# AdaLN block: phase-memory mixing, then top-2 expert feed-forward

A Trainium2 kernel in raw Bass, and a series of changes to it. Each change is traced through the code, then its result is given.

The kernel handles 4 batches of 1024 tokens in windows of 512, so every engine runs eight window bodies, with batch 0 of each time window unrolled and the other batches in a `Fori` loop. In each body the sync engine loads `xa` and `xr`, the tensor engine transposes and projects through PSUM, the scalar engine makes the sines and cosines, and the vector and gpsimd engines form products and running sums. Work for a window is finished late: its output projection is completed, and its second normalisation and router logits are computed, during the next body, or after the bodies for the last window. After the windows the tokens are gathered into expert blocks, run through four-stage pipelined `step` functions, gathered back and added to the stored residual. Ordering comes from hand-written semaphores whose awaited counts are computed from the window, unit or block index.

## The inputs

The reference program's inputs, by name, type and shape:

~~~text
L0_attn_x: float32 [4, 1024, 256]
L0_attn_Wk: float32 [256, 1024]
L0_attn_Wv: float32 [256, 1024]
L0_attn_Wo: float32 [1024, 256]
L0_attn_gate: float32 [16, 2]
L0_attn_freqs: float32 [16, 64]
L0_ffn_router_w: float32 [256, 16]
L0_ffn_gate_w: float32 [16, 256, 256]
L0_ffn_up_w: float32 [16, 256, 256]
L0_ffn_down_w: float32 [16, 256, 256]
L0_c: float32 [4, 256]
L0_wmod: float32 [256, 1536]
~~~

## The kernel

This version passes the check below. Parts that the changes do not touch are left out, as marked.

~~~python
import concourse.bass as bass
from concourse import mybir
from contextlib import ExitStack
import math
import numpy as np
def adaln_block(nc, x, wk_d, wv_d, wo_d, gate_d, freqs_d, router_d, egate_d, eup_d, edown_d, c_d, wmod_d, out):
    fp32, i32, bf16 = mybir.dt.float32, mybir.dt.int32, mybir.dt.bfloat16
    ALU, ACT, AX = mybir.AluOpType, mybir.ActivationFunctionType, mybir.AxisListType
    ds = bass.ds
    B, T, D = x.shape
    P = 128
    H, HD = freqs_d.shape
    CH = H * HD
    CB = CH // P
    WIN = 512
    NW = T // WIN
    Q = WIN // P
    KT = D // P
    NG = NW * B
    NU = NG * CB
    N = B * T
    NT = N // P
    TB = T // P
    E = router_d.shape[1]
    EH = egate_d.shape[2]
    TOPK = 2
    CAP = max(1, math.ceil(N * TOPK / E * 1.25))
    NBLK = -(-(N * TOPK // P + E) // 4) * 4
    assert KT == 2 and EH == 2 * P and NBLK <= P and NG == 8 and CB % 2 == 0
    PHASE = 10.0
    TWO_PI = 2.0 * math.pi
    TURN = float(np.nextafter(np.float32(TWO_PI), np.float32(0)))
    HALF_PI = float(np.float32(math.pi / 2))
    PI = float(np.nextafter(np.float32(math.pi), np.float32(0)))
    MAGIC = 12582912.0
    C1 = 6.28125
    C2 = float(np.float32(TWO_PI - C1))
    EPS = 1e-5
    NEG = -3.0e38
    x_v = x.rearrange("b (n p) d -> p (b n) d", p=P)
    out_v = out.rearrange("b (n p) d -> p (b n) d", p=P)
    x2_d = nc.dram_tensor("x2_scratch", (N, D), fp32, kind="Internal").ap()
    h2_d = nc.dram_tensor("h2_scratch", (N, D), fp32, kind="Internal").ap()
    y_d = nc.dram_tensor("y_scratch", (NBLK * P, D), fp32, kind="Internal").ap()
# ... lines 45 to 48 left out
    with ctx:
        def sb(name, shape, dt=fp32):
            return ctx.enter_context(nc.sbuf_tensor(name, shape, dt))
        def sem(name):
            return ctx.enter_context(nc.semaphore(name))
        egu = sb("egu", [P, E * KT * 2 * EH])
        egu_v = egu[:, :].rearrange("p (e k n) -> p e k n", e=E, k=KT)
        LATE = 4
# ... lines 57 to 105 left out
        NE = NT * E
# ... lines 107 to 157 left out
        ps = ctx.enter_context(nc.psum_tensor("ps", [P, 8, 512], fp32))
        U, V, WO, TP, MISC = 0, 2, 4, 6, 7
        def S(names):
            return [sem(n) for n in names.split()]
# ... lines 162 to 187 left out
        def wait(eng, s, n):
            if not (isinstance(n, int) and n <= 0):
                eng.wait_ge(s, n)
        def apart(eng, n):
            if not isinstance(n, int):
                if eng is nc.vector:
                    nc.vector.memset(spare[:, 0:1], 0.0)
                else:
                    nc.scalar.activation(spare[:, 2:3], one[:, 0:1], ACT.Copy)
        def bodies(eng, body):
            for w in range(NW):
                body(w, 0, w - 1 if w else None, B - 1)
                with eng.Fori(1, B) as b:
                    body(w, b, w, b - 1)
        @block.sync
        def _(sp):
            sp.dma_start(cT[:, 0, :], c_d[:, 0:P].rearrange("b p -> p b"), allow_slow_non_contiguous=True).then_inc(c_in, 16)
            sp.dma_start(cT[:, 1, :], c_d[:, P:2 * P].rearrange("b p -> p b"), allow_slow_non_contiguous=True).then_inc(c_in, 16)
            sp.dma_start(wmod, wmod_d.rearrange("(k p) n -> p k n", p=P)).then_inc(wmod_in, 16)
            def body(w, b, wp, bp):
                g = w * B + b
                wait(sp, tp1_done, KT * g)
                sp.dma_start(xa[:, :, :], x_v[:, ds(b * TB + w * Q, Q), :]).then_inc(xa_in, 16)
                if isinstance(b, int) and w == 0:
                    sp.dma_start(wk[:, :, :], wk_d.rearrange("(k p) n -> p k n", p=P)).then_inc(wk_in, 16)
                    sp.dma_start(wv[:, :, :], wv_d.rearrange("(k p) n -> p k n", p=P)).then_inc(wv_in, 16)
                    for hh in range(P // HD):
                        sp.dma_start(gcol[hh * HD:(hh + 1) * HD, :, :],
                                     gate_d.rearrange("(c h) g -> h c g", h=P // HD)[hh, :, :].partition_broadcast(HD)
                                     ).then_inc(small_in, 16)
                        sp.dma_start(fcol[hh * HD:(hh + 1) * HD, :],
                                     freqs_d.rearrange("(c h) d -> h d c", h=P // HD)[hh, :, :],
                                     allow_slow_non_contiguous=True).then_inc(small_in, 16)
                    sp.dma_start(rw[:, :, :], router_d.rearrange("(k p) n -> p k n", p=P)).then_inc(small_in, 16)
                    sp.dma_start(wo[:, :, :], wo_d.rearrange("(c p) n -> p c n", p=P)).then_inc(wo_in, 16)
                    for e in range(E - LATE):
                        for half, src in enumerate((egate_d, eup_d)):
                            sp.dma_start(egu_v[:, e, :, half * EH:(half + 1) * EH],
                                         src[e, :, :].rearrange("(k p) n -> p k n", p=P)).then_inc(egu_in, 16)
                if wp is not None:
                    wait(sp, x2_done, g)
                    sp.dma_start(x2_v[:, ds(bp * TB + wp * Q, Q), :], xr[:, :, :]).then_inc(x2_out, 16)
                    wait(sp, h2_done, g)
                    sp.dma_start(h2_v[:, ds(bp * TB + wp * Q, Q), :], h2[:, :, :]).then_inc(h2_out, 16)
                    wait(sp, x2_out, 16 * g)
                    wait(sp, h2_out, 16 * g)
                sp.dma_start(xr[:, :, :], x_v[:, ds(b * TB + w * Q, Q), :]).then_inc(xr_in, 16)
            bodies(sp, body)
            sp.wait_ge(x2_done, NG)
            sp.dma_start(x2_v[:, ds((B - 1) * TB + (NW - 1) * Q, Q), :], xr[:, :, :]).then_inc(x2_out, 16)
            sp.wait_ge(h2_done, NG)
            sp.dma_start(h2_v[:, ds((B - 1) * TB + (NW - 1) * Q, Q), :], h2[:, :, :]).then_inc(h2_out, 16)
            sp.wait_ge(pair_done, NU)
            sp.wait_ge(fpos_done, NU)
            for e in range(E - LATE, E):
                for half, src in enumerate((egate_d, eup_d)):
                    sp.dma_start(egu_v[:, e, :, half * EH:(half + 1) * EH],
                                 src[e, :, :].rearrange("(k p) n -> p k n", p=P)).then_inc(elate_in, 16)
            for e in range(0, E, 4):
                sp.dma_start(edn_v[:, e:e + 4, :, :],
                             edown_d[e:e + 4, :, :].rearrange("e (k p) n -> p e k n", p=P)).then_inc(elate_in, 16)
            with sp.Fori(0, NBLK // 4) as i:
                for s in range(4):
                    sp.wait_ge(by_copied, i * 4 + s + 1)
                    sp.dma_start(y_v[:, ds(i * 4 + s, 1), :], ysb[:, s:s + 1, :]).then_inc(ystor[s], 16)
            sp.wait_ge(x2_out, 16 * NG)
            def last_sums(i, first):
                for s in range(4):
                    if not first:
                        sp.wait_ge(ostor[s], i * 16)
                    sp.dma_start(xf[:, s:s + 1, :], x2_v[:, ds(i * 4 + s, 1), :]).then_inc(xf_in[s], 16)
                for s in range(4):
                    sp.wait_ge(csum_done, i * 4 + s + 1)
                    sp.dma_start(out_v[:, ds(i * 4 + s, 1), :], xf[:, s:s + 1, :]).then_inc(ostor[s], 16)
            last_sums(0, True)
            with sp.Fori(1, NT // 4) as i:
                last_sums(i, False)
            for s in range(4):
                sp.wait_ge(ostor[s], 16 * (NT // 4))
        @block.tensor
        def _(pe):
            pe.wait_ge(silu_done, 1)
            pe.wait_ge(wmod_in, 16)
            for j in range(2 * KT):
                for k in range(KT):
                    last = nc.tensor.matmul(ps[:, MISC, j * B:(j + 1) * B], wmod[:, k, j * P:(j + 1) * P], csT[:, k, :],
# ... lines 274 to 276 left out
            for b in range(B):
                pair = U if b % 2 == 0 else V
                if b >= 2:
                    pe.wait_ge(modr_copied, b - 1)
# ... lines 281 to 288 left out
            def project_out(u, cb):
                wait(pe, mixed_done, u + 1)
                for q in range(Q):
                    last = nc.tensor.matmul(ps[:, WO + q // 2, (q % 2) * D:(q % 2 + 1) * D],
                                            o_t[:, cb % 2, q * P:(q + 1) * P], wo[:, cb, :],
                                            start=(cb == 0 and q % 2 == 0), stop=(cb == CB - 1), skip_group_check=True)
                last.then_inc(wo_done, 1)
            def transposes(src, k, done):
                for q in range(Q):
                    last = nc.tensor.transpose(ps[:, TP, q * P:(q + 1) * P], src[:, q, k * P:(k + 1) * P], ident[:, :])
                last.then_inc(done, 1)
            def router(g):
                wait(pe, h2_done, g + 1)
                for k in range(KT):
                    if k == 0:
                        wait(pe, hT_done, KT * (g + 2) if not isinstance(g, int) or g < NG - 1 else KT * NG)
                    else:
                        wait(pe, h2T_done, KT * g + 1)
                    transposes(h2, k, tp2_done)
                wait(pe, h2T_done, KT * (g + 1))
                for q in range(Q):
                    for k in range(KT):
                        last = nc.tensor.matmul(ps[:, MISC, q * E:(q + 1) * E], h2T[:, k, q * P:(q + 1) * P], rw[:, k, :],
                                                start=(k == 0), stop=(k == KT - 1))
                last.then_inc(lg_done, 1)
            def body(w, b, wp, bp):
                g = w * B + b
                u0 = g * CB
                wait(pe, xn_done, g + 1)
                for k in range(KT):
                    if k:
                        wait(pe, hT_done, KT * g + k)
                    transposes(xa, k, tp1_done)
                wait(pe, hT_done, KT * (g + 1))
                if isinstance(b, int) and w == 0:
                    pe.wait_ge(wk_scaled, 1)
                    pe.wait_ge(wv_in, 16)
                    pe.wait_ge(wo_in, 16)
                    pe.wait_ge(modr_copied, B)
                for cb in range(CB):
                    u = u0 + cb
                    wait(pe, r_done, u - 1)
                    for k in range(KT):
                        last = nc.tensor.matmul(ps[:, U + cb % 2, :], wk[:, k, cb * P:(cb + 1) * P], hT[:, k, :],
                                                start=(k == 0), stop=(k == KT - 1))
                    last.then_inc(k_done, 1)
                    wait(pe, vcopy_done, u - 1)
                    for k in range(KT):
                        last = nc.tensor.matmul(ps[:, V + cb % 2, :], wv[:, k, cb * P:(cb + 1) * P], hT[:, k, :],
                                                start=(k == 0), stop=(k == KT - 1))
                    last.then_inc(v_done, 1)
                    lag = 3
                    if wp is not None or cb >= lag:
                        if cb == lag:
                            wait(pe, wo_read, g)
                        project_out(u - lag, (cb - lag) % CB)
                    if cb == 5 and wp is not None:
                        router(g - 1)
# ... lines 347 to 355 left out
            last.then_inc(rt_rank, 1)
            def map_four(i, first):
                for s in range(4):
                    pe.wait_ge(hot_done, i * 4 + s + 1)
                    nc.tensor.matmul(ps[:, MISC, 0:P], pos_hot[:, s, :], blk_hot[:, s, :], start=(first and s == 0),
                                     stop=True, skip_group_check=True).then_inc(map_mm, 1)
            map_four(0, True)
            with pe.Fori(1, NT // 2) as i:
# ... lines 364 to 367 left out
            pe.wait_ge(elate_in, 16 * (2 * LATE + 4))
            def step(j, s, lo=0, hi=3):
                if lo <= 0 <= hi:
                    pe.wait_ge(gath[s % 4], 16 * (j // 4 + 1) if isinstance(j, int) else 16 * ((j - s % 4) // 4) + 16)
                    wait(pe, bxT_done, j - 1)
                    for k in range(KT):
                        last = nc.tensor.transpose(ps[:, 0 + s % 2, k * P:(k + 1) * P], xg[:, s % 4, k * P:(k + 1) * P], ident[:, :])
                    last.then_inc(bt_done, 1)
                if lo <= 1 <= hi:
                    e = pe.value_load(eblki[0:1, ds(j - 1, 1)], min_val=0, max_val=E - 1)
                    wait(pe, bxT_done, j)
                    wait(pe, bhid_done, j - 2)
                    for k in range(KT):
                        last = nc.tensor.matmul(ps[:, 2 + (s - 1) % 2, :], xgT[:, k, (s - 1) % 4, :], egu_v[:, ds(e, 1), k, :],
                                                start=(k == 0), stop=(k == KT - 1))
                    last.then_inc(bgu_done, 1)
                if lo <= 2 <= hi:
                    wait(pe, bhid_done, j - 1)
                    wait(pe, bhT_done, j - 3)
                    for k in range(KT):
                        last = nc.tensor.transpose(ps[:, 4 + s % 2, k * P:(k + 1) * P], hid[:, s % 2, k * P:(k + 1) * P], ident[:, :])
                    last.then_inc(bht_done, 1)
                if lo <= 3 <= hi:
                    e = pe.value_load(eblki[0:1, ds(j - 3, 1)], min_val=0, max_val=E - 1)
                    wait(pe, bhT_done, j - 2)
                    wait(pe, by_copied, j - 4)
                    for k in range(KT):
                        last = nc.tensor.matmul(ps[:, 6 + (s - 3) % 2, 0:D], hidT[:, k, (s - 3) % 4, :], edn_v[:, ds(e, 1), k, :],
                                                start=(k == 0), stop=(k == KT - 1))
                    last.then_inc(by_done, 1)
            for j in range(8):
                step(j, j % 4, 0, j)
            with pe.Fori(2, NBLK // 4) as i:
                for s in range(4):
                    step(i * 4 + s, s)
            for j in range(3):
                step(NBLK + j, j, j + 1, 3)
        @block.scalar
        def _(act):
            act.wait_ge(c_in, 32)
            act.activation(csT[:, :, :], cT[:, :, :], ACT.Silu).then_inc(silu_done, 1)
            for b in range(B):
                act.wait_ge(modr_mm, b + 1)
                pair = U if b % 2 == 0 else V
                act.activation(modr[:, b, :, :].rearrange("p s d -> p (s d)"),
                               ps[:, pair:pair + 2, :].rearrange("p a n -> p (a n)"), ACT.Copy).then_inc(modr_copied, 1)
            act.wait_ge(small_in, 80)
            act.wait_ge(modc_done, 1)
            act.wait_ge(iota_done, 1)
            def copy_h2T(g):
                for k in range(KT):
                    wait(act, tp2_done, KT * g + k + 1)
                    act.activation(h2T[:, k, :], ps[:, TP, :], ACT.Copy).then_inc(h2T_done, 1)
            def body(w, b, wp, bp):
                g = w * B + b
                u0 = g * CB
                tables = isinstance(b, int)
                for k in range(KT):
                    wait(act, tp1_done, KT * g + k + 1)
                    wait(act, v_done, u0)
                    apart(act, b)
                    act.activation(hT[:, k, :], ps[:, TP, :], ACT.Identity, scale=modc[:, KT + k, ds(b, 1)],
                                   bias=modc[:, k, ds(b, 1)]).then_inc(hT_done, 1)
                for cb in range(CB):
                    u = u0 + cb
                    s = cb % 2
                    if tables:
                        m = w * CB + cb
                        wait(act, tab_done, m)
                        act.activation(phi[:, :], trow[:, w * WIN:(w + 1) * WIN], ACT.Copy,
                                       scale=fcol[:, cb:cb + 1]).then_inc(phi_done, 1)
                        act.wait_ge(phi_done, m + 1)
                        act.activation(nphi[:, :], phi[:, :], ACT.Copy, scale=1.0 / TWO_PI, bias=MAGIC).then_inc(nphi_mid, 1)
                        act.wait_ge(nphi_mid, m + 1)
                        act.activation(nphi[:, :], nphi[:, :], ACT.Copy, bias=-MAGIC).then_inc(nphi_done, 1)
                    wait(act, k_done, u + 1)
                    wait(act, r_done, u)
                    act.activation(t_t[:, :], ps[:, U + s, :], ACT.Copy, bias=MAGIC).then_inc(t_done, 1)
                    wait(act, v_done, u + 1)
                    wait(act, dpos_done, u - 1)
                    wait(act, dassoc_done, u - 1)
                    wait(act, trig_done, u)
                    act.activation(vg[:, s, 0, :], ps[:, V + s, :], ACT.Copy, scale=gcol[:, cb, 0:1])
                    lb, lc = (b, cb - 1) if cb else (bp, CB - 1)
                    if w == 0 and (cb or wp is not None):
                        act.activation(tcarry[:, ds(lb, 1), lc, :].rearrange("p a r -> p r a"),
                                       trig[:, 1 - s, :, WIN:WIN + 1], ACT.Copy)
                    if w == 1 and tables and cb == 0:
                        act.activation(tcarry[:, B - 1:B, CB - 1, :].rearrange("p a r -> p r a"),
                                       trig[:, 1 - s, :, WIN:WIN + 1], ACT.Copy)
                    act.activation(vg[:, s, 1, :], ps[:, V + s, :], ACT.Copy, scale=gcol[:, cb, 1:2]).then_inc(vcopy_done, 1)
                    if tables:
                        wait(act, phir_done, m + 1)
                        act.activation(nphi[:, :], phi[:, :], ACT.Abs).then_inc(phia_done, 1)
                        wait(act, fpos_done, u - CB + 1 if w else 0)
                        act.activation(tab[:, cb, 1, :], phi[:, :], ACT.Sin)
                        act.wait_ge(phia_done, m + 1)
                        act.activation(tab[:, cb, 0, :], nphi[:, :], ACT.Sin, scale=-1.0, bias=HALF_PI).then_inc(tab_done, 1)
                    wait(act, r_done, u + 1)
                    wait(act, fassoc_done, u - 1)
                    act.activation(a_t[:, :], r_t[:, :], ACT.Abs).then_inc(abs_done, 1)
                    act.activation(trig[:, s, 1, 1:WIN + 1], r_t[:, :], ACT.Sin, scale=-TURN)
                    act.activation(trig[:, s, :, 0:1], tcarry[:, ds(b, 1), cb, :].rearrange("p a r -> p r a"),
                                   ACT.Copy)
                    act.wait_ge(abs_done, u + 1)
                    act.activation(trig[:, s, 0, 1:WIN + 1], a_t[:, :], ACT.Sin, scale=-TURN, bias=HALF_PI).then_inc(trig_done, 1)
                    if cb == 5 and wp is not None:
                        copy_h2T(g - 1)
# ... lines 476 to 478 left out
            act.activation(expo, expo, ACT.Exp).then_inc(rt_exp, 1)
            act.activation(wgt[:, 1, :], m1[:, 1, :], ACT.Exp).then_inc(rt_exp, 1)
            def step(j, s, lo=0, hi=3):
                if lo <= 1 <= hi:
                    wait(act, bgu_done, j)
                    wait(act, bhid_done, j - 2)
                    act.activation(sg[:, (s - 1) % 2, :], ps[:, 2 + (s - 1) % 2, 0:EH], ACT.Silu).then_inc(bsilu_done, 1)
                if lo <= 2 <= hi:
                    wait(act, bht_done, j - 1)
                    wait(act, by_done, j - 4)
                    act.activation(hidT[:, :, (s - 2) % 4, :], ps[:, 4 + s % 2, 0:2 * P].rearrange("p (k m) -> p k m", k=KT),
                                   ACT.Copy).then_inc(bhT_done, 1)
                if lo <= 3 <= hi:
                    wait(act, by_done, j - 2)
                    if isinstance(j, int):
                        wait(act, ystor[(s - 3) % 4], 16 * ((j - 3) // 4))
                    else:
                        act.wait_ge(ystor[(s - 3) % 4], 4 * (j - 3 - (s - 3) % 4))
                    act.activation(ysb[:, (s - 3) % 4, :], ps[:, 6 + (s - 3) % 2, 0:D], ACT.Copy).then_inc(by_copied, 1)
            act.wait_ge(x2_out, 16 * NG)
            for j in range(8):
                step(j, j % 4, 0, j)
            with act.Fori(2, NBLK // 4) as i:
                for s in range(4):
                    step(i * 4 + s, s)
            for j in range(3):
                step(NBLK + j, j, j + 1, 3)
        @block.vector
        def _(dve):
            v = nc.vector
            chain = [0]
            def link(ins, s=pc_chain):
                chain[0] += 1
                ins.then_inc(s, 1)
                dve.wait_ge(s, chain[0])
            v.memset(one[:, :], 1.0)
            v.memset(mhalf[:, :], -0.5)
# ... lines 516 to 519 left out
            link(v.tensor_copy(modc[:, :, :], ps[:, MISC, 0:2 * KT * B].rearrange("p (j b) -> p j b", b=B)))
            v.tensor_scalar(modc[:, KT:2 * KT, :], modc[:, KT:2 * KT, :], 1.0, None, ALU.add).then_inc(modc_done, 1)
            def ln_stats(src, mv, ve, g, chain_, done):
                for q in range(Q):
                    last = v.bn_stats(bnst[:, q, :], src[:, q, :])
                last.then_inc(chain_, 1)
                wait(dve, chain_, 2 * g + 1)
                apart(dve, g)
                for q in range(Q):
                    last = v.bn_aggr(mv[:, q, :], bnst[:, q, :])
                last.then_inc(chain_, 1)
                wait(dve, chain_, 2 * g + 2)
                v.tensor_scalar(ve[:, :], mv[:, :, 1], EPS, None, ALU.add).then_inc(done, 1)
            def ln_apply(dst, src, mv, rs, done):
                for q in range(Q):
                    last = v.tensor_scalar(dst[:, q, :], src[:, q, :], mv[:, q, 0:1], rs[:, q:q + 1], ALU.subtract, ALU.mult)
                last.then_inc(done, 1)
            def add_heads(g, b, w):
                wait(dve, wo_done, CB * (g + 1))
                if isinstance(g, int):
                    wait(dve, h2_out, 16 * g)
                for q in range(Q):
                    last = v.scalar_tensor_tensor(h2[:, q, :], ps[:, WO + q // 2, (q % 2) * D:(q % 2 + 1) * D],
                                                  isq[:, w * Q + q:w * Q + q + 1], modr[:, ds(b, 1), GA, :], ALU.mult, ALU.mult)
                last.then_inc(wo_read, 1)
                wait(dve, wo_read, g + 1)
                wait(dve, xr_in, 16 * (g + 1))
                v.tensor_tensor(xr[:, :, :], xr[:, :, :], h2[:, :, :], ALU.add).then_inc(x2_done, 1)
                wait(dve, x2_done, g + 1)
                ln_stats(xr, mv2, ve2, g, ln2_chain, var2_done)
            def normalise2(g, b):
                wait(dve, rstd2_done, g + 1)
                ln_apply(h2, xr, mv2, rs2, h2n_done)
                wait(dve, h2n_done, g + 1)
                v.tensor_tensor(h2[:, :, :], h2[:, :, :], modr[:, ds(b, 1), CB1, :].to_broadcast([P, Q, D]), ALU.mult).then_inc(h2c_done, 1)
                wait(dve, h2c_done, g + 1)
                v.tensor_tensor(h2[:, :, :], h2[:, :, :], modr[:, ds(b, 1), SB_, :].to_broadcast([P, Q, D]), ALU.add).then_inc(h2_done, 1)
            def copy_logits(g, b, w):
                wait(dve, lg_done, g + 1)
                v.tensor_scalar(logits[:, ds(b * TB + w * Q, Q), :],
                                ps[:, MISC, 0:Q * E].rearrange("p (q e) -> p q e", q=Q), 1.0, None, ALU.mult).then_inc(lg_copied, 1)
            def turns(u, s):
                wait(dve, t_done, u + 1)
                wait(dve, trig_done, u)
                v.scalar_tensor_tensor(r_t[:, :], t_t[:, :], MAGIC, ps[:, U + s, :], ALU.subtract, ALU.subtract).then_inc(r_done, 1)
            def assoc_sums(u, s, w, b, cb):
                wait(dve, trig_done, u + 1)
                wait(dve, vcopy_done, u + 1)
                wait(dve, pair_done, u - 1)
                v.tensor_tensor(prod[:, s, 2:4, :], vg[:, s, 1:2, :].to_broadcast([P, 2, WIN]), trig[:, s, :, 0:WIN],
                                ALU.mult).then_inc(dassoc_done, 1)
                wait(dve, dassoc_done, u + 1)
                for r in (2, 3):
                    last = v.tensor_tensor_scan(prod[:, s, r, :], one[:, 0:1].to_broadcast([P, WIN]), prod[:, s, r, :],
                                                scarry[:, ds(b, 1), cb, r] if w else 0.0, ALU.mult, ALU.add)
                last.then_inc(sassoc_done, 1)
            def pos_sums(u, s, w, b, cb):
                wait(dve, dpos_done, u + 1)
                for r in (0, 1):
                    last = v.tensor_tensor_scan(prod[:, s, r, :], one[:, 0:1].to_broadcast([P, WIN]), prod[:, s, r, :],
                                                scarry[:, ds(b, 1), cb, r] if w else 0.0, ALU.mult, ALU.add)
                last.then_inc(spos_done, 1)
                wait(dve, spos_done, u + 1)
                wait(dve, sassoc_done, u + 1)
                v.tensor_scalar(scarry[:, ds(b, 1), cb, :].rearrange("p a r -> p r a"),
                                prod[:, s, :, WIN - 1:WIN], 1.0, None, ALU.mult).then_inc(carry_done, 1)
            def assoc_probe(u, s):
                wait(dve, carry_done, u + 1)
                v.tensor_tensor(prod[:, s, 2:4, :], prod[:, s, 2:4, :], trig[:, s, :, 1:WIN + 1], ALU.mult).then_inc(fassoc_done, 1)
            def pairs(u, s):
                wait(dve, fpos_done, u + 1)
                wait(dve, fassoc_done, u + 1)
                wait(dve, mixed_done, u)
                pv = prod[:, s, :, :].rearrange("p (a c) t -> p a c t", c=2)
                v.tensor_tensor(ssum[:, :, :], pv[:, :, 0, :], pv[:, :, 1, :], ALU.add).then_inc(pair_done, 1)
            def table_angles(w, cb):
                m = w * CB + cb
                wait(dve, nphi_done, m + 1)
                v.scalar_tensor_tensor(phi[:, :], nphi[:, :], -C1, phi[:, :], ALU.mult, ALU.add).then_inc(phir_mid, 1)
                wait(dve, phir_mid, 2 * m + 1)
                v.scalar_tensor_tensor(phi[:, :], nphi[:, :], -C2, phi[:, :], ALU.mult, ALU.add).then_inc(phir_mid, 1)
                wait(dve, phir_mid, 2 * m + 2)
                v.tensor_scalar(phi[:, :], phi[:, :], PI, -PI, ALU.min, ALU.max).then_inc(phir_done, 1)
            def body(w, b, wp, bp):
                g = w * B + b
                u0 = g * CB
                tables = isinstance(b, int)
                wait(dve, xa_in, 16 * (g + 1))
                ln_stats(xa, mv1, ve1, g, ln1_chain, var1_done)
                if tables and w == 0:
                    dve.wait_ge(modr_copied, B)
                    v.tensor_scalar(modr[:, :, CB1, :], modr[:, :, CB1, :], 1.0, None, ALU.add)
                    sgn = ssum[:, :, :].rearrange("p a (c d) -> p (a c) d", d=D)
                    for which in (GA, GB):
                        link(v.tensor_scalar(sgn, modr[:, :, which, :], 0.0, 2.0, ALU.is_ge, ALU.mult))
                        link(v.scalar_tensor_tensor(modr[:, :, which, :], modr[:, :, which, :], -1.0,
                                                    modr[:, :, which, :], ALU.mult, ALU.max))
                        link(v.tensor_scalar(modr[:, :, which, :], modr[:, :, which, :], 0.25, None, ALU.max))
                        link(v.scalar_tensor_tensor(modr[:, :, which, :], sgn, 1.0, modr[:, :, which, :],
                                                    ALU.subtract, ALU.mult))
                    dve.wait_ge(wk_in, 16)
                    v.tensor_scalar(wk[:, :, :], wk[:, :, :], PHASE / TWO_PI, None, ALU.mult).then_inc(wk_scaled, 1)
                if wp is None:
                    wait(dve, rstd1_done, g + 1)
                    ln_apply(xa, xa, mv1, rs1, xn_done)
                for cb in range(CB):
                    u = u0 + cb
                    s = cb % 2
                    lw, lb, lc = (w, b, cb - 1) if cb else (wp, bp, CB - 1)
                    if lw is None:
                        table_angles(w, cb)
                        turns(u, s)
                        continue
                    assoc_sums(u - 1, 1 - s, lw, lb, lc)
                    if cb == 0:
                        wait(dve, rstd1_done, g + 1)
                        ln_apply(xa, xa, mv1, rs1, xn_done)
                    if tables:
                        table_angles(w, cb)
                    if cb:
                        turns(u, s)
                    pos_sums(u - 1, 1 - s, lw, lb, lc)
                    assoc_probe(u - 1, 1 - s)
                    if wp is not None or cb >= 2:
                        pairs(u - 2, s)
                    if cb == 0:
                        turns(u, s)
                    if cb == 3 and wp is not None:
                        add_heads(g - 1, bp, wp)
                    if cb == 4 and wp is not None:
                        normalise2(g - 1, bp)
                    if cb == 7 and wp is not None:
                        copy_logits(g - 1, bp, wp)
            bodies(dve, body)
            s = (CB - 1) % 2
# ... lines 655 to 663 left out
            def step_(ins):
                link(ins, rt)
            def over_e(ap):
                return ap.unsqueeze(2).to_broadcast([P, NT, E])
            dve.wait_ge(rt_iota, 4)
            dve.wait_ge(lg_copied, NG)
            dve.wait_ge(mixed_done, NU)
            dve.wait_ge(wo_done, NU)
# ... lines 672 to 722 left out
            step_(v.tensor_copy(blkf[:, :, :], posi[:, :, :]))
            def hot_four(i, first):
                for s in range(4):
                    n, k = i * 2 + s // 2, s % 2
                    if not first:
                        dve.wait_ge(map_mm, i * 4 + s - 3)
                    v.tensor_scalar(pos_hot[:, s, :], iota_p, posf[:, k, ds(n, 1)], None, ALU.is_equal)
                    v.tensor_scalar(blk_hot[:, s, :], iota_p, blkf[:, k, ds(n, 1)], tokf[:, ds(n, 1)],
                                    ALU.is_equal, ALU.mult).then_inc(hot_done, 1)
# ... lines 732 to 740 left out
            dve.wait_ge(rt_exp, 2)
            step_(v.tensor_reduce(zsum[:, :], expo, AX.X, ALU.add))
            step_(v.reciprocal(wgt[:, 0, :], zsum[:, :]))
            step_(v.tensor_tensor(wgt[:, 1, :], wgt[:, 1, :], wgt[:, 0, :], ALU.mult))
            step_(v.tensor_tensor(wgt[:, :, :], wgt[:, :, :], keep[:, :, :], ALU.mult))
            def step(j, s, lo=0, hi=3):
                if lo <= 0 <= hi:
                    wait(dve, bt_done, j + 1)
                    wait(dve, bgu_done, j - 3)
                    v.tensor_copy(xgT[:, :, s % 4, :], ps[:, 0 + s % 2, 0:2 * P].rearrange("p (k m) -> p k m", k=KT)).then_inc(bxT_done, 1)
                if lo <= 1 <= hi:
                    wait(dve, bsilu_done, j)
                    wait(dve, bht_done, j - 2)
                    v.tensor_tensor(hid[:, (s - 1) % 2, :], sg[:, (s - 1) % 2, :], ps[:, 2 + (s - 1) % 2, EH:2 * EH],
                                    ALU.mult).then_inc(bhid_done, 1)
            for j in range(8):
                step(j, j % 4, 0, j)
            with dve.Fori(2, NBLK // 4) as i:
                for s in range(4):
                    step(i * 4 + s, s)
            step(NBLK, 0, 1, 3)
            with dve.Fori(0, B) as b:
                for nn in range(TB):
                    n = b * TB + nn
                    s = nn % 4
                    dve.wait_ge(yg[s], (b * (TB // 4) + nn // 4) * 32 + 32)
                    v.tensor_scalar(y0[:, s, :], y0[:, s, :], wgt[:, 0, ds(n, 1)], None, ALU.mult).then_inc(cw0_done, 1)
                    dve.wait_ge(cw0_done, n + 1)
                    v.scalar_tensor_tensor(y0[:, s, :], y1[:, s, :], wgt[:, 1, ds(n, 1)], y0[:, s, :], ALU.mult,
                                           ALU.add).then_inc(cw1_done, 1)
                    dve.wait_ge(cw1_done, n + 1)
                    v.tensor_tensor(y0[:, s, :], y0[:, s, :], modr[:, ds(b, 1), GB, :], ALU.mult).then_inc(cgb_done, 1)
                    dve.wait_ge(cgb_done, n + 1)
                    dve.wait_ge(xf_in[s], (b * (TB // 4) + nn // 4) * 16 + 16)
                    v.tensor_tensor(xf[:, s, :], xf[:, s, :], y0[:, s, :], ALU.add).then_inc(csum_done, 1)
        @block.gpsimd
        def _(pool):
            gp = nc.gpsimd
            gp.memset(ident[:, :], 0.0).then_inc(ident_done, 1)
            gp.iota(trow[:, :], [[1, T]], base=0, channel_multiplier=0, allow_small_or_imprecise_dtypes=True).then_inc(iota_done, 1)
            gp.iota(tcol[:, :], [[P, TB]], base=1, channel_multiplier=1, allow_small_or_imprecise_dtypes=True).then_inc(isq_done, 1)
            gp.iota(tokf[:, :], [[P, NT]], base=0, channel_multiplier=1, allow_small_or_imprecise_dtypes=True)
            pool.wait_ge(ident_done, 1)
# ... lines 784 to 788 left out
            def rstd(var, dst, ve, n, done):
                wait(pool, var, n)
                gp.tensor_tensor(dst[:, :], ve[:, :], mhalf[:, 0:Q], ALU.pow).then_inc(done, 1)
            def pos_products(u, s, cb, w):
                wait(pool, vcopy_done, u + 1)
                wait(pool, tab_done, w * CB + cb + 1)
                wait(pool, pair_done, u - 1)
                gp.tensor_tensor(prod[:, s, 0:2, :], vg[:, s, 0:1, :].to_broadcast([P, 2, WIN]), tab[:, cb, :, :],
                                 ALU.mult).then_inc(dpos_done, 1)
            def mix(u, s):
                wait(pool, pair_done, u + 1)
                wait(pool, wo_done, u - 1)
                gp.tensor_tensor(o_t[:, s, :], ssum[:, 0, :], ssum[:, 1, :], ALU.add).then_inc(mixed_done, 1)
            def pos_probe(u, s, cb):
                wait(pool, carry_done, u + 1)
                gp.tensor_tensor(prod[:, s, 0:2, :], prod[:, s, 0:2, :], tab[:, cb, :, :], ALU.mult).then_inc(fpos_done, 1)
            def body(w, b, wp, bp):
                g = w * B + b
                u0 = g * CB
                rstd(var1_done, rs1, ve1, g + 1, rstd1_done)
                for cb in range(CB):
                    u = u0 + cb
                    s = cb % 2
                    lw, lc = (w, cb - 1) if cb else (wp, CB - 1)
                    if lw is None:
                        continue
                    pos_products(u - 1, 1 - s, lc, lw)
                    if wp is not None or cb >= 3:
                        mix(u - 3, 1 - s)
                    pos_probe(u - 1, 1 - s, lc)
                    if cb == 3 and wp is not None:
                        rstd(var2_done, rs2, ve2, g, rstd2_done)
# ... lines 821 to 828 left out
            pool.wait_ge(trig_done, NU)
            gp.iota(iota_p, [[1, P]], base=0, channel_multiplier=0, allow_small_or_imprecise_dtypes=True).then_inc(rt_iota, 1)
            gp.iota(e16, [[1, E]], base=-E, channel_multiplier=0, allow_small_or_imprecise_dtypes=True).then_inc(rt_iota, 1)
            gp.memset(onesb, 1.0).then_inc(rt_iota, 1)
            pool.wait_ge(rt_iota, 3)
            gp.affine_select(out=triu, in_=onesb, compare_op=ALU.is_gt, fill=0.0, base=0,
                             pattern=[[1, P]], channel_multiplier=-1).then_inc(rt_iota, 1)
            pool.wait_ge(map_done, 1)
            pool.wait_ge(h2_out, 16 * NG)
            def gather(j, s, first_round):
                if not first_round:
                    pool.wait_ge(gath[s], 4 * (j - s))
                    pool.wait_ge(bt_done, j - 3)
                wait(pool, carried, j)
                gp.tensor_copy(idxc[:, s, 0:1], mapi[:, ds(j, 1)]).then_inc(idx_done, 1)
                pool.wait_ge(idx_done, j + 1)
                gp.tensor_tensor(spare[:, 4:5], one[:, 0:1], one[:, 0:1], ALU.mult).then_inc(carried, 1)
                gp.indirect_dma_start(out=xg[:, s, :], out_offset=None, in_=h2_d,
                                      in_offset=bass.IndirectOffsetOnAxis(ap=idxc[:, s, 0:1], axis=0)).then_inc(gath[s], 16)
# ... lines 848 to 852 left out
            for s in range(4):
                pool.wait_ge(ystor[s], 16 * (NBLK // 4))
            pool.wait_ge(gath[3], 16 * (NBLK // 4))
            def gather_y(n, s, first_round):
                if not first_round:
                    pool.wait_ge(csum_done, n - 3)
                wait(pool, carried, NBLK + n)
                gp.tensor_copy(idxc[:, s, :], gsi[:, ds(n, 1), :].rearrange("p a k -> p (a k)")).then_inc(cidx_done, 1)
                pool.wait_ge(cidx_done, n + 1)
                gp.tensor_tensor(spare[:, 4:5], one[:, 0:1], one[:, 0:1], ALU.mult).then_inc(carried, 1)
                gp.indirect_dma_start(out=y0[:, s, :], out_offset=None, in_=y_d,
                                      in_offset=bass.IndirectOffsetOnAxis(ap=idxc[:, s, 0:1], axis=0)).then_inc(yg[s], 16)
                gp.indirect_dma_start(out=y1[:, s, :], out_offset=None, in_=y_d,
                                      in_offset=bass.IndirectOffsetOnAxis(ap=idxc[:, s, 1:2], axis=0)).then_inc(yg[s], 16)
            for n in range(4):
                gather_y(n, n, True)
# ... lines 869 to 871 left out
_INS = ['L0_attn_x', 'L0_attn_Wk', 'L0_attn_Wv', 'L0_attn_Wo', 'L0_attn_gate', 'L0_attn_freqs', 'L0_ffn_router_w',
        'L0_ffn_gate_w', 'L0_ffn_up_w', 'L0_ffn_down_w', 'L0_c', 'L0_wmod']
_OUTS = [((4, 1024, 256), 'float32')]
def kernel(**inputs):
# ... lines 876 to 881 left out
    for name in _INS:
        a = _np.ascontiguousarray(inputs[name])
        arrays[f"in_{name}_dram"] = a
        args.append(nc.dram_tensor(f"in_{name}_dram", a.shape, _mybir.dt.from_np(a.dtype), kind="ExternalInput").ap())
    for i, (shape, dtype) in enumerate(_OUTS):
        dt = _mybir.dt.from_np(_np.dtype(dtype))
        args.append(nc.dram_tensor(f"out_{i}_dram", shape, dt, kind="ExternalOutput").ap())
# ... lines 889 to 892 left out
~~~

## The check

Each version is built for the chip and then run in the instruction-level simulator with its race detector on. The run must end, and the outputs must be finite and agree with the reference within bounds. A version can fail by a data race (a PSUM bank conflict among them), a semaphore race, a deadlock, NaN or inf, wrong values, a read of memory that it has not written, or a refusal by the build. The simulator fills memory that was never written with NaN and refuses most reads of bytes that still belong to an earlier tile.

## Change 1, to the kernel above

~~~diff
--- before.py
+++ after.py
@@ -227,11 +227,12 @@
                 if wp is not None:
                     wait(sp, x2_done, g)
                     sp.dma_start(x2_v[:, ds(bp * TB + wp * Q, Q), :], xr[:, :, :]).then_inc(x2_out, 16)
+                    wait(sp, x2_out, 16 * g)
+                wait(sp, h2n_done, g)
+                sp.dma_start(xr[:, :, :], x_v[:, ds(b * TB + w * Q, Q), :]).then_inc(xr_in, 16)
+                if wp is not None:
                     wait(sp, h2_done, g)
                     sp.dma_start(h2_v[:, ds(bp * TB + wp * Q, Q), :], h2[:, :, :]).then_inc(h2_out, 16)
-                    wait(sp, x2_out, 16 * g)
-                    wait(sp, h2_out, 16 * g)
-                sp.dma_start(xr[:, :, :], x_v[:, ds(b * TB + w * Q, Q), :]).then_inc(xr_in, 16)
             bodies(sp, body)
             sp.wait_ge(x2_done, NG)
             sp.dma_start(x2_v[:, ds((B - 1) * TB + (NW - 1) * Q, Q), :], xr[:, :, :]).then_inc(x2_out, 16)
@@ -251,17 +252,13 @@
                     sp.wait_ge(by_copied, i * 4 + s + 1)
                     sp.dma_start(y_v[:, ds(i * 4 + s, 1), :], ysb[:, s:s + 1, :]).then_inc(ystor[s], 16)
             sp.wait_ge(x2_out, 16 * NG)
-            def last_sums(i, first):
-                for s in range(4):
-                    if not first:
-                        sp.wait_ge(ostor[s], i * 16)
+            with sp.Fori(0, NT // 4) as i:
+                for s in range(4):
+                    sp.wait_ge(ostor[s], i * 16)
                     sp.dma_start(xf[:, s:s + 1, :], x2_v[:, ds(i * 4 + s, 1), :]).then_inc(xf_in[s], 16)
                 for s in range(4):
                     sp.wait_ge(csum_done, i * 4 + s + 1)
                     sp.dma_start(out_v[:, ds(i * 4 + s, 1), :], xf[:, s:s + 1, :]).then_inc(ostor[s], 16)
-            last_sums(0, True)
-            with sp.Fori(1, NT // 4) as i:
-                last_sums(i, False)
             for s in range(4):
                 sp.wait_ge(ostor[s], 16 * (NT // 4))
         @block.tensor
@@ -306,6 +303,7 @@
                         wait(pe, h2T_done, KT * g + 1)
                     transposes(h2, k, tp2_done)
                 wait(pe, h2T_done, KT * (g + 1))
+                wait(pe, lg_copied, g)
                 for q in range(Q):
                     for k in range(KT):
                         last = nc.tensor.matmul(ps[:, MISC, q * E:(q + 1) * E], h2T[:, k, q * P:(q + 1) * P], rw[:, k, :],
@@ -395,9 +393,9 @@
                         last = nc.tensor.matmul(ps[:, 6 + (s - 3) % 2, 0:D], hidT[:, k, (s - 3) % 4, :], edn_v[:, ds(e, 1), k, :],
                                                 start=(k == 0), stop=(k == KT - 1))
                     last.then_inc(by_done, 1)
-            for j in range(8):
-                step(j, j % 4, 0, j)
-            with pe.Fori(2, NBLK // 4) as i:
+            for j in range(4):
+                step(j, j, 0, j)
+            with pe.Fori(1, NBLK // 4) as i:
                 for s in range(4):
                     step(i * 4 + s, s)
             for j in range(3):
@@ -417,6 +415,7 @@
             def copy_h2T(g):
                 for k in range(KT):
                     wait(act, tp2_done, KT * g + k + 1)
+                    wait(act, lg_done, g)
                     act.activation(h2T[:, k, :], ps[:, TP, :], ACT.Copy).then_inc(h2T_done, 1)
             def body(w, b, wp, bp):
                 g = w * B + b
@@ -496,9 +495,9 @@
                         act.wait_ge(ystor[(s - 3) % 4], 4 * (j - 3 - (s - 3) % 4))
                     act.activation(ysb[:, (s - 3) % 4, :], ps[:, 6 + (s - 3) % 2, 0:D], ACT.Copy).then_inc(by_copied, 1)
             act.wait_ge(x2_out, 16 * NG)
-            for j in range(8):
-                step(j, j % 4, 0, j)
-            with act.Fori(2, NBLK // 4) as i:
+            for j in range(4):
+                step(j, j, 0, j)
+            with act.Fori(1, NBLK // 4) as i:
                 for s in range(4):
                     step(i * 4 + s, s)
             for j in range(3):
@@ -536,8 +535,8 @@
                 last.then_inc(done, 1)
             def add_heads(g, b, w):
                 wait(dve, wo_done, CB * (g + 1))
-                if isinstance(g, int):
-                    wait(dve, h2_out, 16 * g)
+                wait(dve, h2_out, 16 * g)
+                wait(dve, tp2_done, KT * g)
                 for q in range(Q):
                     last = v.scalar_tensor_tensor(h2[:, q, :], ps[:, WO + q // 2, (q % 2) * D:(q % 2 + 1) * D],
                                                   isq[:, w * Q + q:w * Q + q + 1], modr[:, ds(b, 1), GA, :], ALU.mult, ALU.mult)
@@ -753,9 +752,9 @@
                     wait(dve, bht_done, j - 2)
                     v.tensor_tensor(hid[:, (s - 1) % 2, :], sg[:, (s - 1) % 2, :], ps[:, 2 + (s - 1) % 2, EH:2 * EH],
                                     ALU.mult).then_inc(bhid_done, 1)
-            for j in range(8):
-                step(j, j % 4, 0, j)
-            with dve.Fori(2, NBLK // 4) as i:
+            for j in range(4):
+                step(j, j, 0, j)
+            with dve.Fori(1, NBLK // 4) as i:
                 for s in range(4):
                     step(i * 4 + s, s)
             step(NBLK, 0, 1, 3)
~~~

The change reloads `xr` before storing `h2`, moves the `h2_out` wait into `add_heads`, adds further waits, folds `last_sums` into one loop and shortens the peeled expert steps. Two things are to be checked: whether the `xr` reload follows every read of the old window by `normalise2` and the `x2_v` store, and whether `add_heads` overwrites `h2` only after its store and transposes have finished.

Sync body `g` stores window `g - 1` from `xr`, then meets `wait(sp, x2_out, 16 * g)`. Exactly `g` stores have been issued, so that count means all have landed. Next comes `wait(sp, h2n_done, g)`. `normalise2(g - 1)` reads `xr` in the four instructions of `ln_apply(h2, xr, mv2, rs2, h2n_done)`, and the last carries the increment; the Trainium skill's PSUM page gives the vector queue as strict FIFO. The reload follows both readers, and `ln_stats` reads `xr` earlier in that queue. That increment comes in vector body `g`, while `add_heads(g)`, which needs the reload, comes after that body.

`add_heads(g)` awaits `16 * g` on `h2_out` and `2 * g` on `tp2_done`. Sync bodies 1 to `g` add 16 each, and `router(0)` to `router(g - 1)` add 2 each. Both readers of the old `h2` are therefore finished, and neither needs `add_heads(g)`. In body `g` the new `lg_copied` and `lg_done` waits ask for `g - 1`, which `copy_logits(g - 2)` and `router(g - 2)` give in body `g - 1`.

The single loop awaits `ostor[s]` of 0 on its first trip, then one store per earlier trip. Expert steps 4 to 7 keep their counts: for `j` = 7 both forms of the `ystor` wait give 16.

Verdict: it passes the check.

Result: the version passed the check.

## Change 2, to the kernel above

~~~diff
--- before.py
+++ after.py
@@ -306,6 +306,7 @@
                         wait(pe, h2T_done, KT * g + 1)
                     transposes(h2, k, tp2_done)
                 wait(pe, h2T_done, KT * (g + 1))
+                wait(pe, lg_copied, g)
                 for q in range(Q):
                     for k in range(KT):
                         last = nc.tensor.matmul(ps[:, MISC, q * E:(q + 1) * E], h2T[:, k, q * P:(q + 1) * P], rw[:, k, :],
@@ -316,8 +317,10 @@
                 u0 = g * CB
                 wait(pe, xn_done, g + 1)
                 for k in range(KT):
-                    if k:
-                        wait(pe, hT_done, KT * g + k)
+                    if k == 0:
+                        wait(pe, h2T_done, KT * (g - 1))
+                    else:
+                        wait(pe, hT_done, KT * g + 1)
                     transposes(xa, k, tp1_done)
                 wait(pe, hT_done, KT * (g + 1))
                 if isinstance(b, int) and w == 0:
~~~

The change makes `router` wait on `lg_copied` before its logits matmuls, and the first transpose of `xa` wait on `h2T_done`. Two things are to be checked: whether `copy_logits` can reach the `lg_copied` count without needing the `router` call that waits for it, and whether `copy_h2T` can reach the `h2T_done` count before that transpose of `xa` is issued.

Tensor body `g` calls `router(g - 1)` at `cb == 5`, where the new line asks `lg_copied` for `g - 1`. `copy_logits(g - 2)` supplies that count in vector body `g - 1` at `cb == 7`, after `lg_done` of `g - 1`, which `router(g - 2)` gave in tensor body `g - 1`. The call that waits is not needed. Moreover `router(g - 1)` has already passed `wait(pe, h2_done, g + 1)`, that is `g`, from `normalise2(g - 1)` in vector body `g` at `cb == 4`. That is issued after `copy_logits(g - 2)` on a queue the Trainium skill's PSUM page gives as strict FIFO.

At `k == 0`, body `g` asks `h2T_done` for `2 * (g - 1)`. For `g` = 0 this is negative and skipped; for `g` = 1 it is 0. From `g` = 2 on, `router(g - 2)` in tensor body `g - 1` has already waited for `KT * (g + 1)`, with its own argument `g - 2`: the same `2 * (g - 1)`, raised by `copy_h2T(g - 2)`. The tensor engine has seen it. For `k` = 1, `KT * g + 1` equals the old count.

Verdict: it passes the check.

Result: the version passed the check.

## Change 3, on top of change 1

~~~diff
--- before.py
+++ after.py
@@ -314,8 +314,10 @@
                 u0 = g * CB
                 wait(pe, xn_done, g + 1)
                 for k in range(KT):
-                    if k:
-                        wait(pe, hT_done, KT * g + k)
+                    if k == 0:
+                        wait(pe, h2T_done, KT * (g - 1))
+                    else:
+                        wait(pe, hT_done, KT * g + 1)
                     transposes(xa, k, tp1_done)
                 wait(pe, hT_done, KT * (g + 1))
                 if isinstance(b, int) and w == 0:
@@ -502,6 +504,12 @@
                     step(i * 4 + s, s)
             for j in range(3):
                 step(NBLK + j, j, j + 1, 3)
+            with act.Fori(0, NT // 4) as i:
+                for s in range(4):
+                    act.wait_ge(yg[s], 32 * i + 32)
+                    apart(act, i)
+                    act.activation(y0[:, s, :], y0[:, s, :], ACT.Copy,
+                                   scale=wgt[:, 0, ds(i * 4 + s, 1)]).then_inc(cw0_done, 1)
         @block.vector
         def _(dve):
             v = nc.vector
@@ -591,14 +599,6 @@
                 wait(dve, mixed_done, u)
                 pv = prod[:, s, :, :].rearrange("p (a c) t -> p a c t", c=2)
                 v.tensor_tensor(ssum[:, :, :], pv[:, :, 0, :], pv[:, :, 1, :], ALU.add).then_inc(pair_done, 1)
-            def table_angles(w, cb):
-                m = w * CB + cb
-                wait(dve, nphi_done, m + 1)
-                v.scalar_tensor_tensor(phi[:, :], nphi[:, :], -C1, phi[:, :], ALU.mult, ALU.add).then_inc(phir_mid, 1)
-                wait(dve, phir_mid, 2 * m + 1)
-                v.scalar_tensor_tensor(phi[:, :], nphi[:, :], -C2, phi[:, :], ALU.mult, ALU.add).then_inc(phir_mid, 1)
-                wait(dve, phir_mid, 2 * m + 2)
-                v.tensor_scalar(phi[:, :], phi[:, :], PI, -PI, ALU.min, ALU.max).then_inc(phir_done, 1)
             def body(w, b, wp, bp):
                 g = w * B + b
                 u0 = g * CB
@@ -624,18 +624,23 @@
                 for cb in range(CB):
                     u = u0 + cb
                     s = cb % 2
+                    if tables:
+                        m = w * CB + cb
+                        wait(dve, nphi_done, m + 1)
+                        v.scalar_tensor_tensor(phi[:, :], nphi[:, :], -C1, phi[:, :], ALU.mult, ALU.add).then_inc(phir_mid, 1)
+                        wait(dve, phir_mid, 2 * m + 1)
+                        v.scalar_tensor_tensor(phi[:, :], nphi[:, :], -C2, phi[:, :], ALU.mult, ALU.add).then_inc(phir_mid, 1)
+                        wait(dve, phir_mid, 2 * m + 2)
+                        v.tensor_scalar(phi[:, :], phi[:, :], PI, -PI, ALU.min, ALU.max).then_inc(phir_done, 1)
                     lw, lb, lc = (w, b, cb - 1) if cb else (wp, bp, CB - 1)
                     if lw is None:
-                        table_angles(w, cb)
                         turns(u, s)
                         continue
                     assoc_sums(u - 1, 1 - s, lw, lb, lc)
                     if cb == 0:
                         wait(dve, rstd1_done, g + 1)
                         ln_apply(xa, xa, mv1, rs1, xn_done)
-                    if tables:
-                        table_angles(w, cb)
-                    if cb:
+                    else:
                         turns(u, s)
                     pos_sums(u - 1, 1 - s, lw, lb, lc)
                     assoc_probe(u - 1, 1 - s)
@@ -762,8 +767,6 @@
                 for nn in range(TB):
                     n = b * TB + nn
                     s = nn % 4
-                    dve.wait_ge(yg[s], (b * (TB // 4) + nn // 4) * 32 + 32)
-                    v.tensor_scalar(y0[:, s, :], y0[:, s, :], wgt[:, 0, ds(n, 1)], None, ALU.mult).then_inc(cw0_done, 1)
                     dve.wait_ge(cw0_done, n + 1)
                     v.scalar_tensor_tensor(y0[:, s, :], y1[:, s, :], wgt[:, 1, ds(n, 1)], y0[:, s, :], ALU.mult,
                                            ALU.add).then_inc(cw1_done, 1)
~~~

The change moves the first `y0` scaling to the scalar engine, inlines `table_angles` ahead of `assoc_sums`, and gates the first `xa` transpose on `h2T_done`. Two things are to be checked: whether the scalar engine's scaling follows both gathers into its slot and the final write of `wgt`, and whether `nphi_done` can reach each awaited count without work the vector engine issues after that wait.

`gather_y` issues two indirect DMAs for slot `s`, each adding 16 to `yg[s]`, and the slot's next pair waits on `csum_done`. So `act.wait_ge(yg[s], 32 * i + 32)` means that both gathers of round `i` have landed. The last write of `wgt` is a `step_`, and its `link` holds the vector engine until the write is done. Only then do its expert steps raise `bxT_done`, which leads through the tensor engine to the `bgu_done` that the scalar engine's expert steps await first. The scaling follows both.

At `g` = 0, `wp` is `None`, so `ln_apply` precedes the `cb` loop; `nphi_done` reaches `CB` there. At `w` = 1, `b` = 0, `g` is 4 and `m` is `CB`. The vector engine now awaits `CB + 1` ahead of `ln_apply(xa, xa, mv1, rs1, xn_done)`. The scalar engine adds that one only after `wait(act, tp1_done, KT * g + k + 1)`, which is 9, with 8 reached. The tensor engine's transposes would give 9, but they wait for `xn_done` of 5, with 4 reached. The fifth is that `ln_apply`. The circle is closed.

Verdict: it deadlocks.

Result: the version deadlocked.

~~~text
DeadlockException: Deadlock detected!
simulate(): machine quiescent with 9 timeline(s) still parked — deadlock:
  Core 0: DVE waits for ACT, ACT waits for PE, PE waits for DVE.
  The program has branches, so an instruction said to be still to come may never run.
  Core 0: DVE is stuck at I-3196 (TensorScalarPtr, kernel.py:630): nphi_done (Sem139) is 8 and must be >= 9. ACT I-1952 (Activation, kernel.py:443) would add 1, but comes 6 instructions after I-1942, where ACT is stuck; 7 more instructions would add to it.
  Core 0: ACT is stuck at I-1942 (EventSemaphore, just before kernel.py:430): tp1_done (Sem127) is 8 and must be >= 9. PE I-570 (Matmult, kernel.py:295) would add 1, but comes 4 instructions after I-566, where PE is stuck; 3 more instructions would add to it.
[cut]
~~~
